# A change to a kernel

A Trainium2 kernel in raw Bass. Each change is traced through the code before it is run; then its result is given, and at the end why.

## The inputs

The reference program's inputs, by name, type and shape:

~~~text
L0_attn_x: float32 [2, 1024, 512]
L0_attn_w_qkv: float32 [3072, 512]
L0_attn_w_o: float32 [512, 2048]
L0_attn_qn_g: float32 [128]
L0_attn_qn_b: float32 [128]
L0_attn_kn_g: float32 [128]
L0_attn_kn_b: float32 [128]
L0_ffn_wq_gate: int32 [1408, 512]
L0_ffn_s_gate: float32 [1408]
L0_ffn_wq_up: int32 [1408, 512]
L0_ffn_s_up: float32 [1408]
L0_ffn_wq_down: int32 [512, 1408]
L0_ffn_s_down: float32 [512]
~~~

## The kernel

This version passes the check below. Parts that the changes do not touch are left out, as marked.

~~~python
from contextlib import ExitStack
import concourse.bass as bass
from concourse import mybir
F32 = mybir.dt.float32
F32R = mybir.dt.float32r
BF16 = mybir.dt.bfloat16
I32 = mybir.dt.int32
ALU = mybir.AluOpType
ACT = mybir.ActivationFunctionType
AX_X = mybir.AxisListType.X
P = 128
B, S, DIM = 2, 1024, 512
H, HKV, D = 16, 4, 128
REP = H // HKV
HID = 1408
EPS = 1e-5
ZERO_POINT = 128.0
KC = DIM // P
NC = HID // P
TILES = B * S // P
TG = 4
TPG = TILES // TG
GTOK = TPG * P
QKV_TILES = (H + 2 * HKV)
NST = S // P
KV_COLS = (REP + 2) * D
QK_COLS = (REP + 1) * D
def ffn_events():
    first = [[] for _ in range(NC)]
    for c in range(NC - 1):
        first[c] = [("g", c + 1), ("u", c + 1), ("d", c + 1)]
# ... lines 32 to 46 left out
def ffn_block(nc, dram, scratch):
# ... lines 48 to 50 left out
    FIRST, MIDDLE, LAST = ffn_events()
    prologue = [("x", t) for t in range(TPG)] + [("g", 0), ("u", 0), ("d", 0)]
    def slots(tg):
        return FIRST if isinstance(tg, int) and tg == 0 else LAST if isinstance(tg, int) and tg == TG - 1 else MIDDLE
    def flat(by_slot):
        return [e for slot in by_slot for e in slot]
    lists = {"pro": prologue, "first": flat(FIRST), "middle": flat(MIDDLE), "last": flat(LAST)}
    def count(events, kinds):
        return sum(e[0] in kinds for e in events)
    def before(tg, kinds):
        if isinstance(tg, int) and tg == 0:
            return count(prologue, kinds)
        return count(prologue, kinds) + count(lists["first"], kinds) + (tg - 1) * count(lists["middle"], kinds)
    RAW = "gudqo"
    STAGED = "qo"
    PRE = "gudx"
    RAW_RING, STAGE_RING, X_RING, H_RING, GU_RING = 2, 2, 2, 2, 3
    ctx = ExitStack()
    with ctx:
        def sb(name, shape, dt=F32):
            return ctx.enter_context(nc.sbuf_tensor(name, shape, dt))
        def sem(name):
            return ctx.enter_context(nc.semaphore(name))
# ... lines 74 to 86 left out
        stats = sb("stats", [P, X_RING, 6])
# ... lines 88 to 93 left out
        prep = ctx.enter_context(nc.psum_tensor("prep", [P, DIM], F32))
        gu = ctx.enter_context(nc.psum_tensor("gu", [P, GU_RING, GTOK], F32))
        y = ctx.enter_context(nc.psum_tensor("y", [P, TPG, DIM], F32))
# ... lines 97 to 121 left out
        def walk(tg):
            seen = []
            for c, events in enumerate(slots(tg)):
                for n, e in enumerate(events):
                    yield c, n, e, list(seen)
                    seen.append(e)
        def prologue_walk():
            for n, e in enumerate(prologue):
                yield 0, n, e, prologue[:n]
        def index(tg, seen, kinds="gudqox"):
            if tg is None:
                return count(seen, kinds)
            return before(tg, kinds) + count(seen, kinds)
        def ring(tg, seen, kinds, n):
            return count(seen, kinds) % n
        def uses(events, kinds, n, slot):
            return len(range(slot, count(events, kinds), n))
        def ring_uses(tg, seen, kinds, n, slot):
            within = uses(seen, kinds, n, slot)
            if tg is None:
                return within
            pro = uses(prologue, kinds, n, slot)
            if isinstance(tg, int) and tg == 0:
                return pro + within
            return (pro + uses(lists["first"], kinds, n, slot) + within
                    + (tg - 1) * uses(lists["middle"], kinds, n, slot))
# ... lines 148 to 163 left out
        def all_walks(engine, body):
            body(None)
            body(0)
            with engine.Fori(1, TG - 1) as tg:
                body(tg)
            body(TG - 1)
        block = ctx.enter_context(nc.Block())
        @block.gpsimd
        def _(pool):
# ... lines 173 to 178 left out
            def rstd_of(n, slot):
                pool.wait_ge(moments_done, n + 1)
                pool.tensor_tensor(veps[:, slot, :], moments[:, slot, 1:2], eps_col[:, :], ALU.add).then_inc(veps_done, 1)
                pool.wait_ge(veps_done, n + 1)
                pool.tensor_tensor(rstd[:, slot, :], veps[:, slot, :], minus_half[:, :], ALU.pow).then_inc(rstd_done, 1)
            def low_of_h(n, s):
                pool.wait_ge(hhi_done, n + 1)
                pool.tensor_tensor(hT[:, s, 1, :], hf[:, s, :], hT[:, s, 0, :], ALU.subtract).then_inc(hlo_done, 1)
            def body(tg):
                events = prologue_walk() if tg is None else walk(tg)
                todo = {}
                for c, n, e, seen in events:
                    todo.setdefault(c, []).append((e, seen))
                for c in range(1 if tg is None else NC):
                    for e, seen in todo.get(c, []):
                        if e[0] == "x":
                            rstd_of(index(tg, seen, "x"), ring(tg, seen, "x", X_RING))
                    if tg is not None:
                        low_of_h(tg * NC + c, c % H_RING)
# ... lines 198 to 224 left out
            def store(tg, e, seen):
                kind, n = e
                if kind in STAGED:
                    slot = ring(tg, seen, STAGED, STAGE_RING)
                    done = 0 if isinstance(tg, int) and tg == 0 else before(tg, kind)
                    out = (wqkvT_out if kind == "q" else woT_out)[done + n]
                    sp.wait_ge(lo_done, index(tg, seen) + 1)
                    sp.dma_start(out, stage[:, slot].bitcast(F32)).then_inc(stage_out[slot], 16)
                if kind == "x" and n == TPG - 1:
                    group = 0 if tg is None else tg + 1
                    sp.wait_ge(lo_done, index(tg, seen) + 1)
                    sp.dma_start(xT_out[group], xT[:, group % 2].bitcast(F32)).then_inc(xT_stored, 16)
            def store_gate(tg, t):
                sp.wait_ge(g_done, tg * TPG + t + 1)
                sp.dma_start(gate_out[tg * TPG + t], gbuf[:, t % 2, :]).then_inc(g_out[t % 2], 16)
            def body(tg):
                events = [(c, e, seen) for c, _, e, seen in (prologue_walk() if tg is None else walk(tg))]
                for k in range(min(2, len(events))):
                    load(tg, *events[k][1:])
                at = 0
                for c in range(1 if tg is None else NC):
                    while at < len(events) and events[at][0] == c:
                        store(tg, *events[at][1:])
                        if at + 2 < len(events):
                            load(tg, *events[at + 2][1:])
                        at += 1
                    if c == 0 and tg is not None and not (isinstance(tg, int) and tg == 0):
                        for t in range(TPG):
                            store_gate(tg - 1, t)
# ... lines 254 to 264 left out
        def destination(tg, e, seen, part):
            kind, n = e
            if kind == "x":
                parity = 0 if tg is None else (tg + 1) % 2
                return xT[:, parity, n, part]
            if kind in "gu":
                return (wgT if kind == "g" else wuT)[:, part, :, n * P:(n + 1) * P]
            if kind == "d":
                return wdT[:, part, n, :].rearrange("p (c n) -> p c n", c=KC)
            return stage[:, ring(tg, seen, STAGED, STAGE_RING), part]
# ... lines 275 to 295 left out
            def silu(tg, c):
                n = tg * NC + c
                act.wait_ge(gate_done, n + 1)
                if c >= H_RING:
                    act.wait_ge(hlo_done, n - H_RING + 1)
                elif not (isinstance(tg, int) and tg == 0):
                    act.wait_ge(hlo_done, tg * NC)
                act.activation(hf[:, c % H_RING, :], gu[:, (2 * c) % GU_RING, :], ACT.Silu,
                               scale=s_col[:, 0, c:c + 1]).then_inc(silu_done, 1)
            def high_of_h(tg, c):
                n = tg * NC + c
                act.wait_ge(h_done, n + 1)
                if c >= H_RING:
                    act.wait_ge(down_done, n - H_RING + 1)
                elif not (isinstance(tg, int) and tg == 0):
                    act.wait_ge(down_done, tg * NC - (1 - c) if c else tg * NC)
                act.copy(hT[:, c % H_RING, 0, :], hf[:, c % H_RING, :]).then_inc(hhi_done, 1)
            def gates(tg):
                for t in range(TPG):
                    act.wait_ge(yscaled, tg * TPG + t + 1)
                    act.activation(gbuf[:, t % 2, :], gbuf[:, t % 2, :], ACT.Silu).then_inc(g_done, 1)
            def body(tg):
                todo = {}
                for c, n, e, seen in (prologue_walk() if tg is None else walk(tg)):
                    todo.setdefault(c, []).append((e, seen))
                if tg is None:
                    for e, seen in todo[0]:
                        high(tg, e, seen)
                    return
                for c in range(NC):
                    events = todo.get(c, [])
                    for k, step in enumerate((lambda: silu(tg, c), lambda: high_of_h(tg, c), lambda: None, lambda: None)):
                        if k < len(events):
                            high(tg, *events[k])
                        step()
                    if c == 0 and not (isinstance(tg, int) and tg == 0):
                        gates(tg - 1)
# ... lines 333 to 335 left out
        def _(dve):
            def ready(tg, e, seen):
                kind, n = e
                if kind in "gud":
# ... lines 340 to 342 left out
                    dve.tensor_scalar(raw[:, slot, :], raw[:, slot, :].bitcast(I32), -ZERO_POINT, None,
                                      ALU.add).then_inc(pre_done, 1)
                if kind == "x":
                    slot = ring(tg, seen, "x", X_RING)
                    k = index(tg, seen, "x")
                    dve.wait_ge(x_in[slot], 16 * (ring_uses(tg, seen, "x", X_RING, slot) + 1))
                    dve.bn_stats(stats[:, slot, :], xin[:, slot, :]).then_inc(stats_done, 1)
                    dve.wait_ge(stats_done, k + 1)
                    dve.tensor_copy(touched[:, :], stats[:, slot, 0:1])
                    dve.bn_aggr(moments[:, slot, :], stats[:, slot, :]).then_inc(moments_done, 1)
                    dve.wait_ge(rstd_done, k + 1)
                    dve.tensor_scalar(xin[:, slot, :], xin[:, slot, :], moments[:, slot, 0:1], rstd[:, slot, :],
                                      ALU.subtract, ALU.mult).then_inc(pre_done, 1)
            def low(tg, e, seen):
                dve.wait_ge(hi_done, index(tg, seen) + 1)
                dve.tensor_tensor(destination(tg, e, seen, 1), bank, destination(tg, e, seen, 0),
                                  ALU.subtract).then_inc(lo_done, 1)
            def gated(tg, c):
                n = tg * NC + c
                dve.wait_ge(up_done, n + 1)
                dve.wait_ge(silu_done, n + 1)
                dve.scalar_tensor_tensor(hf[:, c % H_RING, :], gu[:, (2 * c + 1) % GU_RING, :], s_col[:, 1, c:c + 1],
                                         hf[:, c % H_RING, :], ALU.mult, ALU.mult).then_inc(h_done, 1)
            def scale_y(tg):
                dve.wait_ge(down_done, (tg + 1) * NC)
                for t in range(TPG):
                    if t >= 2 or not (isinstance(tg, int) and tg == 0):
                        dve.wait_ge(g_out[t % 2], 16 * (tg * (TPG // 2) + t // 2))
                    dve.tensor_tensor(gbuf[:, t % 2, :], y[:, t, :], sd_row[:, :], ALU.mult).then_inc(yscaled, 1)
            def body(tg):
                todo = {}
                events = [(c, e, seen) for c, _, e, seen in (prologue_walk() if tg is None else walk(tg))]
                for c, e, seen in events:
                    todo.setdefault(c, []).append((e, seen))
                following = [(e, seen) for _, e, seen in events][1:]
                if tg is None:
                    ready(tg, *todo[0][0])
                    for e, seen in todo[0]:
                        if following:
                            ready(tg, *following.pop(0))
                        low(tg, e, seen)
                    return
                ready(tg, *events[0][1:])
                for c in range(NC):
                    slot_events = todo.get(c, [])
                    for k in range(4):
                        if k < len(slot_events):
                            if following:
                                ready(tg, *following.pop(0))
                            low(tg, *slot_events[k])
                        if k == 1:
                            gated(tg, c)
                    if c == 0 and not (isinstance(tg, int) and tg == 0):
                        scale_y(tg - 1)
# ... lines 397 to 400 left out
        def _(pe):
            pe.wait_ge(ident_ready, 1)
            def turn(tg, e, seen):
                kind, n = e
                if kind in PRE:
# ... lines 406 to 409 left out
                i = index(tg, seen)
                if not (isinstance(i, int) and i == 0):
                    pe.wait_ge(lo_done, i)
                src = xin[:, ring(tg, seen, "x", X_RING), :] if kind == "x" else raw[:, ring(tg, seen, RAW, RAW_RING), :]
# ... lines 414 to 416 left out
            def hidden(tg, c, side):
                w = (wgT, wuT)[side]
                use = 2 * c + side
                if use >= GU_RING:
                    n = tg * NC + (use - GU_RING) // 2
                    pe.wait_ge(silu_done if (use - GU_RING) % 2 == 0 else h_done, n + 1)
                elif not (isinstance(tg, int) and tg == 0):
                    pe.wait_ge(silu_done, tg * NC)
                    pe.wait_ge(h_done, tg * NC)
# ... lines 426 to 432 left out
            def down(tg, c):
                pe.wait_ge(hlo_done, tg * NC + c + 1)
                if c == 0 and not (isinstance(tg, int) and tg == 0):
                    pe.wait_ge(yscaled, tg * TPG)
                for t in range(TPG):
                    for hp, wp in ((0, 0), (0, 1), (1, 0)):
                        last = pe.matmul(y[:, t, :], hT[:, c % H_RING, hp, t * P:(t + 1) * P], wdT[:, wp, c, :],
                                         start=(c == 0 and hp == wp == 0), stop=(c == NC - 1 and hp == 1))
                last.then_inc(down_done, 1)
            def body(tg):
                todo = {}
                for c, n, e, seen in (prologue_walk() if tg is None else walk(tg)):
                    todo.setdefault(c, []).append((e, seen))
                if tg is None:
                    for e, seen in todo[0]:
                        turn(tg, e, seen)
                    pe.wait_ge(lo_done, len(prologue))
                    return
                for c in range(NC):
                    events = todo.get(c, [])
                    if c == 0:
                        pe.wait_ge(lo_done, before(tg, "gudqox"))
                    elif isinstance(tg, int) and tg == 0:
                        pe.wait_ge(lo_done, before(0, "gudqox") + sum(len(s) for s in FIRST[:c]))
                    steps = [lambda: hidden(tg, c, 0), lambda: hidden(tg, c, 1)]
                    if c > 0:
                        steps.append(lambda: down(tg, c - 1))
                    elif not (isinstance(tg, int) and tg == 0):
                        steps.append(lambda: down(tg - 1, NC - 1))
                    else:
                        steps.append(lambda: None)
                    for k, step in enumerate(steps):
                        if k < len(events):
                            turn(tg, *events[k])
                        step()
                    if len(events) > 3:
                        turn(tg, *events[3])
            all_walks(pe, body)
            down(TG - 1, NC - 1)
QT = 4
UNITS = 2 * REP
HALF = NST // 2
HEAD_RING = 4
LAG = 2
PT_RING = 3
MASKED = -3.0e38
def blocks_of(u):
    return QT * (u // REP + 1)
def blocks_before(u):
    return sum(blocks_of(v) for v in range(u))
BLOCKS = blocks_before(UNITS)
FRONT = ()
STAGES = (("qkv", 0), ("norm", 1), ("affine", 2), ("rope", 4), ("turn", 5))
def token_tiles(tiles, at, gap):
    return [(at + gap * m + late, (kind, n)) for m, n in enumerate(tiles) for kind, late in STAGES]
def opening():
    order = {kind: m for m, kind in enumerate(("turn", "rope", "norm", "affine", "qkv"))}
    placed = sorted(token_tiles(range(HALF), 0, 2), key=lambda p: (p[0], order[p[1][0]]))
    return [step for _, step in placed] + [("spare_k",)] + [("S", 0, t) for t in range(QT)] + [("spare_v",)]
def schedule(another):
    order = {kind: m for m, kind in enumerate(("turn", "rope", "norm", "affine", "qkv"))}
    beside = token_tiles(range(HALF, NST), 0, 2)
    first = blocks_before(REP)
    if another:
        beside += token_tiles(range(HALF), first + 1, 4)
    beside += [(first + late, ("out", t)) for t, late in enumerate((3, 4, 6, 7))]
    blocks = [(u, j) for u in range(UNITS) for j in range(blocks_of(u))]
    steps = []
    for k, (u, j) in enumerate(blocks):
        steps.append(("T", u, j))
        here = sorted((step for at, step in beside if at == k), key=lambda e: order.get(e[0], 9))
        steps += [step for step in here if step[0] in FRONT]
        if another and (u, j) == (UNITS - 1, 0):
            steps.append(("spare_k",))
        if u + 1 < UNITS or another:
            where = (0, 0, 1, 1) if blocks_of(u) == QT else (0, 1, 2, 3)
            steps += [("S", (u + 1) % UNITS, t) for t in range(QT) if where[t] == j]
        steps += [step for step in here if step[0] not in FRONT]
        if k >= LAG:
            steps.append(("PV", *blocks[k - LAG]))
            if another and blocks[k - LAG] == (UNITS - 1, HALF - 1):
                steps.append(("spare_v",))
    steps += [("PV", *e) for e in blocks[-LAG:]]
    steps += [("out", QT + t) for t in range(QT)]
    return steps
def attention_block(nc, dram, scratch, out):
    x, cos, ssin, norms = (dram[k] for k in ("x", "cos", "ssin", "norms"))
    xT_in, wqkvT_in, woT_in, gate_in = scratch
    HEADS = REP + 1
    ctx = ExitStack()
    with ctx:
        def sb(name, shape, dt=F32):
            return ctx.enter_context(nc.sbuf_tensor(name, shape, dt))
        def sem(name):
            return ctx.enter_context(nc.semaphore(name))
        wT = sb("wT", [P, 2, KC, KV_COLS], F32R)
        woT = sb("woT", [P, 2, REP, DIM], F32R)
        xt = sb("xt", [P, 2, 2, KC, P], F32R)
        qk = sb("qk", [P, 2, HEADS, S], F32R)
        v = sb("v", [P, 2, NST, D], F32R)
        k_spare = sb("k_spare", [P, 2, HALF * P], F32R)
        v_spare = sb("v_spare", [P, 2, HALF, D], F32R)
        pbuf = sb("pbuf", [P, 2, sum(QT + t + 1 for t in range(QT)) * P])
        pT = sb("pT", [P, PT_RING, 2, QT * P], F32R)
        aT = sb("aT", [P, 2, REP, QT * P], F32R)
        yacc = sb("yacc", [P, NST, DIM])
        cos_sb = sb("cos_sb", [P, NST, D // 2])
        ssin_sb = sb("ssin_sb", [P, NST, D])
        rows = sb("rows", [P, 2, HEADS, D])
        heads = sb("heads", [P, HEAD_RING, QK_COLS])
        rotated = sb("rotated", [P, QK_COLS])
        xg = sb("xg", [P, 2, 2, DIM])
# ... lines 545 to 547 left out
        zeros = sb("zeros", [P, P])
        stats = sb("stats2", [P, 2, HEADS, 6])
        moments = sb("moments2", [P, 2, HEADS, 2])
        veps = sb("veps2", [P, 2, HEADS])
# ... lines 552 to 560 left out
        mask = pbuf[:, 1, 0:P]
        s_ps = ctx.enter_context(nc.psum_tensor("s_ps", [P, 2, S], F32))
        t_ps = ctx.enter_context(nc.psum_tensor("t_ps", [P, 2, QT * P], F32))
        o_ps = ctx.enter_context(nc.psum_tensor("o_ps", [P, 2, QT * P], F32))
        consts_made = sem("consts_made")
        consts_ready = sem("consts_ready")
        tables_in = sem("tables_in")
        rows_ready = sem("rows_ready")
        w_in = sem("w_in")
        wo_in = sem("wo_in")
        xt_in = [sem(f"xt_in{i}") for i in range(2)]
        qkv_done = sem("qkv_done")
        stats_done = sem("stats_done2")
        moments_done = sem("moments_done2")
        veps_done = sem("veps_done2")
        rstd_done = sem("rstd_done2")
        nbias_done = sem("nbias_done")
        norm_done = sem("norm_done")
        vhi_done = sem("vhi_done")
        vlo_done = sem("vlo_done")
        raw_done = sem("raw_done")
        affine_step = sem("affine_step")
        affine_done = sem("affine_done")
        cosed = sem("cosed")
        rope_done = sem("rope_done")
        turned = sem("turned2")
        qkhi_done = sem("qkhi_done")
        qklo_done = sem("qklo_done")
        khi_moved = sem("khi_moved")
        klo_moved = sem("klo_moved")
        v_free = sem("v_free")
        vhi_moved = sem("vhi_moved")
        vlo_moved = sem("vlo_moved")
        s_done = sem("s_done")
        max_done = sem("max_done")
        exp_done = sem("exp_done")
        linv_done = sem("linv_done")
        p_done = sem("p_done")
        pt_turned = sem("pt_turned")
        pthi_done = sem("pthi_done")
        ptlo_done = sem("ptlo_done")
        pv_done = sem("pv_done")
        ahi_done = sem("ahi_done")
# ... lines 604 to 611 left out
        def every_head(engine, body):
            body(-1, True, False)
            for b in range(B):
                with engine.Fori(b * HKV, (b + 1) * HKV - 1) as it:
                    body(it, True, False)
                body((b + 1) * HKV - 1, b + 1 < B, True)
        def steps_of(it, another):
            steps = opening() if isinstance(it, int) and it < 0 else schedule(another)
            held = [("S", 0, QT - 2), ("S", 0, QT - 1)]
            if isinstance(it, int) and it < 0:
                held = [None, None]
            at = 0
            for step in steps:
                slot = last = None
                if step[0] in ("S", "qkv", "turn"):
                    slot, last = at % 2, (held[at % 2], at < 2)
                    held[at % 2] = step
                    at += 1
                yield step, slot, last
        def tile_count(it, n):
            return HALF + it * NST + (n + HALF) % NST
        def s_count(it, u, t):
            return it * (UNITS * QT) + (u * QT + t if u else UNITS * QT + t)
        def cols(t, u):
            return (QT * (u // REP) + t + 1) * P
        def weights(u, t, c0, c1):
            at = sum(QT + s + 1 for s in range(t)) * P
            return pbuf[:, u % 2, at + c0:at + c1]
        def first_col(u, j):
            r = j - QT * (u // REP)
            return min(max(r, 0), 2) * P
        def out_bank(i):
            return 1 if i < QT else i % 2
        def k_place(n, part):
            if n < HALF:
                return k_spare[:, part, n * P:(n + 1) * P]
            return qk[:, part, REP, n * P:(n + 1) * P]
        def v_place(n, part):
            return v_spare[:, part, n, :] if n < HALF else v[:, part, n, :]
        def results_before(it):
            return (it // HKV) * NST
        block = ctx.enter_context(nc.Block())
        @block.sync
        def _(sp):
            def load_w(kv):
                for s, tile in enumerate([kv * REP + h for h in range(REP)] + [H + kv, H + HKV + kv]):
                    sp.dma_start(wT[:, :, :, s * D:(s + 1) * D].bitcast(F32), wqkvT_in[tile]).then_inc(w_in, 16)
            def load_x(it, b, n):
                k = tile_count(it, n)
                if not (isinstance(k, int) and k < 2):
                    sp.wait_ge(qkv_done, k - 1)
                sp.dma_start(xt[:, n % 2].bitcast(F32), xT_in[b * (TG // B) + n // TPG, :, n % TPG]).then_inc(xt_in[n % 2], 16)
# ... lines 664 to 666 left out
            for part in range(2):
                for dst, src in ((rows[:, part, 0:REP, :], norms[part]), (rows[:, part, REP:HEADS, :], norms[2 + part])):
                    sp.dma_start(dst, src.rearrange("(o a d) -> o a d", o=1, a=1).to_broadcast([P, dst.shape[1], D])).then_inc(tables_in, 16)
            sp.dma_start(cos_sb[:, :, :], cos).then_inc(tables_in, 16)
            sp.dma_start(ssin_sb[:, :, :], ssin).then_inc(tables_in, 16)
            load_x(-1, 0, 2)
            load_x(-1, 0, 3)
            def head(it, b, another, final):
                kv = it - b * HKV
                load_x(it, b, HALF)
                load_x(it, b, HALF + 1)
                sp.wait_ge(out_done, 1 + it * NST)
                for h in range(REP):
                    sp.dma_start(woT[:, :, h, :].bitcast(F32), woT_in[kv * REP + h]).then_inc(wo_in, 16)
                load_x(it, b, HALF + 2)
                load_x(it, b, HALF + 3)
                if final:
                    load_result(it, 0)
                    load_result(it, 1)
                if another:
                    sp.wait_ge(qkv_done, tile_count(it, NST - 1) + 1)
                    load_w(0 if final else kv + 1)
                    for n in range(HALF):
                        load_x(it, b + 1 if final else b, n)
                if final:
                    for i in range(NST):
                        k = results_before(it) + i
                        sp.wait_ge(fin_done, k + 1)
                        sp.dma_start(out[k], xg[:, i % 2, 0, :]).then_inc(stored[i % 2], 16)
                        if i + 2 < NST:
                            load_result(it, i + 2)
            def load_result(it, i):
                k = results_before(it) + i
                if k >= 2:
                    sp.wait_ge(stored[i % 2], 16 * (k // 2))
                sp.dma_start(xg[:, i % 2, 0, :], x[k]).then_inc(xg_in[i % 2], 16)
                sp.dma_start(xg[:, i % 2, 1, :], gate_in[k]).then_inc(xg_in[i % 2], 16)
# ... lines 704 to 707 left out
            for i in range(2):
                sp.wait_ge(stored[i], 16 * (B * NST // 2))
        @block.gpsimd
        def _(pool):
            pool.memset(ident[:, :], 0.0).then_inc(consts_made, 1)
            pool.memset(mask, 0.0).then_inc(consts_made, 1)
            pool.memset(zeros[:, :], 0.0).then_inc(consts_made, 1)
            pool.memset(minus_half[:, :], -0.5).then_inc(consts_made, 1)
            pool.memset(minus_one[:, :], -1.0).then_inc(consts_made, 1)
            pool.memset(eps_col[:, :], EPS).then_inc(consts_made, 1)
            pool.wait_ge(consts_made, 6)
            pool.affine_select(out=ident[:, :], in_=ident[:, :], compare_op=ALU.not_equal, fill=1.0,
                               base=0, pattern=[[-1, P]], channel_multiplier=1).then_inc(consts_made, 1)
            pool.affine_select(out=mask, in_=mask, compare_op=ALU.is_ge, fill=MASKED,
                               base=0, pattern=[[-1, P]], channel_multiplier=1).then_inc(consts_made, 1)
            pool.wait_ge(consts_made, 8)
            pool.tensor_copy(identb[:, :], ident[:, :]).then_inc(consts_ready, 1)
            pool.tensor_copy(maskb[:, :], mask).then_inc(consts_ready, 1)
            pool.memset(yacc[:, :, :], 0.0).then_inc(yzero, 1)
            pool.wait_ge(rows_ready, 2)
            def body(it, another, final):
                for (kind, *a), _, _ in steps_of(it, another):
                    if kind == "qkv":
                        n, = a
                        k = tile_count(it, n)
                        pool.wait_ge(moments_done, k + 1)
                        if not (isinstance(k, int) and k < 2):
                            pool.wait_ge(norm_done, k - 1)
                        pool.tensor_tensor(veps[:, n % 2, :], moments[:, n % 2, :, 1],
                                           eps_col[:, :].to_broadcast([P, HEADS]), ALU.add).then_inc(veps_done, 1)
                        pool.wait_ge(veps_done, k + 1)
                        pool.tensor_tensor(rstd[:, n % 2, :], veps[:, n % 2, :],
                                           minus_half[:, :].to_broadcast([P, HEADS]), ALU.pow).then_inc(rstd_done, 1)
                    if kind == "affine":
                        n, = a
                        k = tile_count(it, n)
                        y = heads[:, n % HEAD_RING, :].rearrange("p (h d) -> p h d", d=D)
                        pool.wait_ge(norm_done, k + 1)
                        pool.tensor_tensor(y, y, rows[:, 0], ALU.mult).then_inc(affine_step, 1)
                        pool.wait_ge(affine_step, 2 * k + 1)
                        pool.tensor_tensor(y, y, rows[:, 1], ALU.add).then_inc(affine_step, 1)
                        pool.wait_ge(affine_step, 2 * k + 2)
                        if not (isinstance(k, int) and k < 1):
                            pool.wait_ge(rope_done, k)
                        y = heads[:, n % HEAD_RING, :].rearrange("p (h s d) -> p h s d", s=2, d=D // 2)
                        r = rotated[:, :].rearrange("p (h s d) -> p h s d", s=2, d=D // 2)
                        for s in range(2):
                            sine = ssin_sb[:, n:n + 1, s * (D // 2):(s + 1) * (D // 2)].to_broadcast([P, HEADS, D // 2])
                            last = pool.tensor_tensor(r[:, :, s, :], y[:, :, 1 - s, :], sine, ALU.mult)
                        last.then_inc(affine_done, 1)
                    if kind == "S":
                        u, t = a
                        k = s_count(it, u, t)
                        pool.wait_ge(exp_done, k + 1)
                        pool.tensor_tensor(linv[:, u % 2, t:t + 1], lsum[:, u % 2, t:t + 1], minus_one[:, :],
                                           ALU.pow).then_inc(linv_done, 1)
                        pool.wait_ge(linv_done, k + 1)
                        w = weights(u, t, 0, cols(t, u))
                        pool.tensor_tensor(w, w, linv[:, u % 2, t:t + 1].to_broadcast([P, cols(t, u)]),
                                           ALU.mult).then_inc(p_done, 1)
            every_head(pool, body)
        @block.scalar
        def _(act):
            def body(it, another, final):
                for (kind, *a), slot, _ in steps_of(it, another):
                    if kind == "qkv":
                        n, = a
                        k = tile_count(it, n)
                        act.wait_ge(qkv_done, k + 1)
                        act.copy(v_place(n, 0), s_ps[:, slot, QK_COLS:KV_COLS]).then_inc(vhi_done, 1)
                        if not (isinstance(k, int) and k < HEAD_RING):
                            act.wait_ge(turned, k - HEAD_RING + 1)
                        act.copy(heads[:, n % HEAD_RING, :], s_ps[:, slot, 0:QK_COLS]).then_inc(raw_done, 1)
                    if kind == "norm":
                        n, = a
                        k = tile_count(it, n)
                        act.wait_ge(nbias_done, k + 1)
                        for h in range(HEADS):
                            y = heads[:, n % HEAD_RING, h * D:(h + 1) * D]
                            last = act.activation(y, y, ACT.Identity, bias=nbias[:, n % 2, h:h + 1], scale=rstd[:, n % 2, h:h + 1])
                        last.then_inc(norm_done, 1)
                    if kind == "turn":
                        n, = a
                        act.wait_ge(turned, tile_count(it, n) + 1)
                        src = s_ps[:, slot, 0:QK_COLS].rearrange("p (h t) -> p h t", t=P)
                        act.copy(qk[:, 0, 0:REP, n * P:(n + 1) * P], src[:, 0:REP, :])
                        act.copy(k_place(n, 0), src[:, REP, :]).then_inc(qkhi_done, 1)
                    if kind == "spare_k":
                        act.wait_ge(qkhi_done, tile_count(it, HALF - 1) + 1)
                        if not (isinstance(it, int) and it < 0):
                            act.wait_ge(s_done, s_count(it, UNITS - 1, QT - 1) + 1)
                        act.copy(qk[:, 0, REP, 0:HALF * P], k_spare[:, 0, :]).then_inc(khi_moved, 1)
                    if kind == "spare_v":
                        act.wait_ge(vhi_done, tile_count(it, HALF - 1) + 1)
                        if not (isinstance(it, int) and it < 0):
                            act.wait_ge(v_free, it + 1)
                        act.copy(v[:, 0, 0:HALF, :], v_spare[:, 0]).then_inc(vhi_moved, 1)
                    if kind == "S":
                        u, t = a
                        act.wait_ge(max_done, s_count(it, u, t) + 1)
                        act.activation(weights(u, t, 0, cols(t, u)), s_ps[:, slot, 0:cols(t, u)], ACT.Exp,
                                       bias=nmax[:, u % 2, t:t + 1], scale=1.0,
                                       accum_out=lsum[:, u % 2, t:t + 1]).then_inc(exp_done, 1)
                    if kind == "T":
                        u, j = a
                        k, c = blocks_before(u) + j, first_col(u, j)
                        act.wait_ge(pt_turned, it * BLOCKS + k + 1)
                        act.copy(pT[:, k % PT_RING, 0, c:], t_ps[:, k % 2, c:]).then_inc(pthi_done, 1)
                    if kind == "PV" and a[1] == blocks_of(a[0]) - 1:
                        u = a[0]
                        act.wait_ge(pv_done, it * UNITS + u + 1)
                        act.copy(aT[:, 0, u % REP, :], o_ps[:, u % 2, :]).then_inc(ahi_done, 1)
            act.wait_ge(consts_ready, 2)
            every_head(act, body)
        @block.vector
        def _(dve):
            dve.sem_inc(added, 1)
            dve.wait_ge(tables_in, 96)
            for part in range(2):
                dve.tensor_scalar(rows[:, part, 0:REP, :], rows[:, part, 0:REP, :], D ** -0.5, None,
                                  ALU.mult).then_inc(rows_ready, 1)
            dve.wait_ge(yzero, 1)
            def body(it, another, final):
                for (kind, *a), slot, _ in steps_of(it, another):
                    if kind == "qkv":
                        n, = a
                        k = tile_count(it, n)
                        dve.wait_ge(vhi_done, k + 1)
                        dve.wait_ge(raw_done, k + 1)
                        dve.tensor_tensor(v_place(n, 1), s_ps[:, slot, QK_COLS:KV_COLS], v_place(n, 0),
                                          ALU.subtract).then_inc(vlo_done, 1)
                        for h in range(HEADS):
                            last = dve.bn_stats(stats[:, n % 2, h, :], heads[:, n % HEAD_RING, h * D:(h + 1) * D])
                        last.then_inc(stats_done, 1)
                        dve.wait_ge(stats_done, k + 1)
                        dve.tensor_copy(touched[:, :], stats[:, n % 2, HEADS - 1, 0:1])
                        for h in range(HEADS):
                            last = dve.bn_aggr(moments[:, n % 2, h, :], stats[:, n % 2, h, :])
                        last.then_inc(moments_done, 1)
                    if kind == "norm":
                        n, = a
                        k = tile_count(it, n)
                        dve.wait_ge(rstd_done, k + 1)
                        if not (isinstance(k, int) and k < 2):
                            dve.wait_ge(norm_done, k - 1)
                        dve.scalar_tensor_tensor(nbias[:, n % 2, :], moments[:, n % 2, :, 0], -1.0, rstd[:, n % 2, :],
                                                 ALU.mult, ALU.mult).then_inc(nbias_done, 1)
                    if kind == "rope":
                        n, = a
                        k = tile_count(it, n)
                        y = heads[:, n % HEAD_RING, :]
                        dve.wait_ge(affine_done, k + 1)
                        dve.tensor_tensor(y.rearrange("p (h d) -> p h d", d=D // 2), y.rearrange("p (h d) -> p h d", d=D // 2),
                                          cos_sb[:, n:n + 1, :].to_broadcast([P, 2 * HEADS, D // 2]), ALU.mult).then_inc(cosed, 1)
                        dve.wait_ge(cosed, k + 1)
                        dve.tensor_tensor(y, y, rotated[:, :], ALU.add).then_inc(rope_done, 1)
                    if kind == "turn":
                        n, = a
                        dve.wait_ge(qkhi_done, tile_count(it, n) + 1)
                        src = s_ps[:, slot, 0:QK_COLS].rearrange("p (h t) -> p h t", t=P)
                        here = qk[:, :, 0:REP, n * P:(n + 1) * P]
                        dve.tensor_tensor(here[:, 1], src[:, 0:REP, :], here[:, 0], ALU.subtract)
                        dve.tensor_tensor(k_place(n, 1), src[:, REP, :], k_place(n, 0), ALU.subtract).then_inc(qklo_done, 1)
                    if kind == "spare_k":
                        dve.wait_ge(qklo_done, tile_count(it, HALF - 1) + 1)
                        if not (isinstance(it, int) and it < 0):
                            dve.wait_ge(s_done, s_count(it, UNITS - 1, QT - 1) + 1)
                        dve.tensor_copy(qk[:, 1, REP, 0:HALF * P], k_spare[:, 1, :]).then_inc(klo_moved, 1)
                    if kind == "spare_v":
                        dve.wait_ge(vlo_done, tile_count(it, HALF - 1) + 1)
                        if not (isinstance(it, int) and it < 0):
                            dve.wait_ge(v_free, it + 1)
                        dve.tensor_copy(v[:, 1, 0:HALF, :], v_spare[:, 1]).then_inc(vlo_moved, 1)
                    if kind == "S":
                        u, t = a
# ... lines 883 to 896 left out
                    if kind == "out":
                        i, = a
                        dve.wait_ge(out_done, 1 + it * NST + i + 1)
                        dve.tensor_tensor(yacc[:, i, :], yacc[:, i, :], o_ps[:, out_bank(i), :], ALU.add).then_inc(added, 1)
                        if final:
                            k = results_before(it) + i
                            dve.wait_ge(added, 1 + it * NST + i + 1)
                            dve.wait_ge(xg_in[i % 2], 32 * (k // 2 + 1))
                            dve.tensor_tensor(yacc[:, i, :], yacc[:, i, :], xg[:, i % 2, 1, :], ALU.mult).then_inc(gated, 1)
                            dve.wait_ge(gated, k + 1)
                            dve.tensor_tensor(xg[:, i % 2, 0, :], yacc[:, i, :], xg[:, i % 2, 0, :], ALU.add).then_inc(fin_done, 1)
                            if another:
                                dve.wait_ge(fin_done, k + 1)
                                dve.memset(yacc[:, i, :], 0.0)
            every_head(dve, body)
        @block.tensor
        def _(pe):
            pe.sem_inc(out_done, 1)
            pe.wait_ge(consts_ready, 2)
            def wait_for_slot(it, last):
                step, earlier = last
                if step is None:
                    return
                kind, *a = step
                it = it - 1 if earlier else it
                if kind == "S":
                    pe.wait_ge(exp_done, s_count(it, *a) + 1)
                if kind == "qkv":
                    pe.wait_ge(vlo_done, tile_count(it, *a) + 1)
                if kind == "turn":
                    pe.wait_ge(qklo_done, tile_count(it, *a) + 1)
            def body(it, another, final):
                for (kind, *a), slot, last_use in steps_of(it, another):
                    if slot is not None:
                        wait_for_slot(it, last_use)
                    if kind == "qkv":
                        n, = a
                        k = tile_count(it, n)
                        if n == 0:
                            pe.wait_ge(w_in, (it + 2) * (16 * (REP + 2)))
                        pe.wait_ge(xt_in[n % 2], (it * (NST // 2) + HALF // 2 + ((n + HALF) % NST) // 2 + 1) * 16)
                        for c in range(KC):
                            for xp, wp in ((0, 0), (0, 1), (1, 0)):
                                lhs = xt[:, n % 2, xp, c, :]
                                first, final_one = c == 0 and xp == wp == 0, c == KC - 1 and xp == 1
                                pe.matmul(s_ps[:, slot, 0:REP * D], lhs, wT[:, wp, c, 0:REP * D], start=first, stop=final_one)
                                last = pe.matmul(s_ps[:, slot, REP * D:KV_COLS], lhs, wT[:, wp, c, REP * D:],
                                                 start=first, stop=final_one)
                        last.then_inc(qkv_done, 1)
                    if kind == "turn":
                        n, = a
                        pe.wait_ge(rope_done, tile_count(it, n) + 1)
                        for h in range(HEADS):
                            last = pe.transpose(s_ps[:, slot, h * P:(h + 1) * P], heads[:, n % HEAD_RING, h * D:(h + 1) * D], ident[:, :])
                        last.then_inc(turned, 1)
                    if kind == "S":
                        u, t = a
                        h, i = u % REP, QT * (u // REP) + t
                        if u == 0 and t == 0:
                            pe.wait_ge(qklo_done, tile_count(it, HALF - 1) + 1)
                            pe.wait_ge(khi_moved, it + 2)
                            pe.wait_ge(klo_moved, it + 2)
                        if u == REP:
                            pe.wait_ge(qklo_done, tile_count(it, HALF + t) + 1)
                        wide = -(-cols(t, u) // 256) * 256
                        for c0 in range(0, wide, 512):
                            c1 = min(wide, c0 + 512)
                            masked = c0 <= i * P < c1
                            for n, (qp, kp) in enumerate(((0, 0), (0, 1), (1, 0))):
                                last = pe.matmul(s_ps[:, slot, c0:c1], qk[:, qp, h, i * P:(i + 1) * P], qk[:, kp, REP, c0:c1],
                                                 start=n == 0, stop=n == 2 and not masked)
                            if masked:
                                last = pe.matmul(s_ps[:, slot, i * P:(i + 1) * P], identb[:, :], maskb[:, :],
                                                 start=False, stop=True)
                        last.then_inc(s_done, 1)
                    if kind == "T":
                        u, j = a
                        k = blocks_before(u) + j
                        if j == 0:
                            pe.wait_ge(p_done, it * UNITS * QT + (u + 1) * QT)
                        if k >= 2:
                            pe.wait_ge(ptlo_done, it * BLOCKS + k - 1)
                        for t in range(first_col(u, j) // P, QT):
                            seen = j <= QT * (u // REP) + t
                            src = weights(u, t, j * P, (j + 1) * P) if seen else zeros[:, :]
                            last = pe.transpose(t_ps[:, k % 2, t * P:(t + 1) * P], src, ident[:, :])
                        last.then_inc(pt_turned, 1)
                    if kind == "PV":
# ... lines 985 to 987 left out
                        if j == 0:
                            if u == 0:
                                pe.wait_ge(added, 1 + it * NST)
                                pe.wait_ge(vhi_moved, it + 1)
                                pe.wait_ge(vlo_moved, it + 1)
                            if u == REP + 1:
                                pe.wait_ge(added, 1 + it * NST + QT)
                            if u >= 2:
                                pe.wait_ge(alo_done, it * UNITS + u - 1)
                        for n, (vp, pp) in enumerate(((0, 0), (0, 1), (1, 0))):
                            last = pe.matmul(o_ps[:, u % 2, c:], v[:, vp, j, :], pT[:, k % PT_RING, pp, c:],
                                             start=j == 0 and n == 0, stop=j == blocks_of(u) - 1 and n == 2)
                        if j == blocks_of(u) - 1:
                            last.then_inc(pv_done, 1)
                        elif (u, j) == (UNITS - 1, HALF - 1):
                            last.then_inc(v_free, 1)
                    if kind == "out":
# ... lines 1005 to 1008 left out
                        elif i < QT:
                            pe.wait_ge(added, 1 + it * NST + i)
                        elif i == QT:
                            pe.wait_ge(alo_done, it * UNITS + UNITS)
                        elif i >= QT + 2:
                            pe.wait_ge(added, 1 + it * NST + i - 1)
                        t = i % QT
                        for h in range(REP):
# ... lines 1017 to 1021 left out
INPUTS = {"x": "L0_attn_x", "wqkv": "L0_attn_w_qkv", "wo": "L0_attn_w_o", "wg": "L0_ffn_wq_gate",
          "wu": "L0_ffn_wq_up", "wd": "L0_ffn_wq_down", "sg": "L0_ffn_s_gate", "su": "L0_ffn_s_up",
          "sd": "L0_ffn_s_down", "qg": "L0_attn_qn_g", "qb": "L0_attn_qn_b", "kg": "L0_attn_kn_g", "kb": "L0_attn_kn_b"}
NORMS = ("qg", "qb", "kg", "kb")
def build_program(nc, t, out):
    xT = nc.dram_tensor("xT_scratch", [TG, P, TPG, 2, KC, P], F32, kind="Internal").ap()
    wqkvT = nc.dram_tensor("wqkvT_scratch", [QKV_TILES, P, 2, KC, P], F32, kind="Internal").ap()
    woT = nc.dram_tensor("woT_scratch", [H, P, 2, KC, P], F32, kind="Internal").ap()
    gate = nc.dram_tensor("gate_scratch", [TILES, P, DIM], F32, kind="Internal").ap()
# ... lines 1031 to 1044 left out
def kernel(**inputs):
# ... lines 1046 to 1056 left out
    handles = {k: nc.dram_tensor(f"in_{k}", a.shape, mybir.dt.from_np(a.dtype), kind="ExternalInput").ap()
               for k, a in arrays.items()}
    out = nc.dram_tensor("out_x", (B, S, DIM), F32, kind="ExternalOutput").ap()
# ... lines 1060 to 1063 left out
~~~

## The check

Each version is built for the chip and then run in the instruction-level simulator with its race detector on. The run must end, and the outputs must be finite and agree with the reference within bounds. A version can fail by a data race, a semaphore race, a deadlock, NaN or inf, wrong values, a read of memory that it has not written, or a refusal by the build. The simulator fills memory that was never written with NaN and refuses most reads of bytes that still belong to an earlier tile.

## Change 1, to the kernel above

~~~diff
--- before.py
+++ after.py
@@ -481,33 +481,40 @@
 def blocks_before(u):
     return sum(blocks_of(v) for v in range(u))
 BLOCKS = blocks_before(UNITS)
-FRONT = ()
-STAGES = (("qkv", 0), ("norm", 1), ("affine", 2), ("rope", 4), ("turn", 5))
+STAGES = (("qkv", 0), ("stats", 1), ("norm", 2), ("affine", 3), ("rope", 5), ("turn", 6))
+ORDER = {kind: m for m, kind in enumerate(("turn", "rope", "norm", "affine", "stats", "qkv"))}
+SECOND_AT, SECOND_GAP = 0, 2
+FIRST_AT, FIRST_GAP = 17, 4
+OUT_AT = (3, 4, 6, 7)
 def token_tiles(tiles, at, gap):
     return [(at + gap * m + late, (kind, n)) for m, n in enumerate(tiles) for kind, late in STAGES]
 def opening():
-    order = {kind: m for m, kind in enumerate(("turn", "rope", "norm", "affine", "qkv"))}
-    placed = sorted(token_tiles(range(HALF), 0, 2), key=lambda p: (p[0], order[p[1][0]]))
+    placed = sorted(token_tiles(range(HALF), 0, 2), key=lambda p: (p[0], ORDER[p[1][0]]))
     return [step for _, step in placed] + [("spare_k",)] + [("S", 0, t) for t in range(QT)] + [("spare_v",)]
+def maxima_first(steps):
+    steps, at = list(steps), 0
+    while at + 1 < len(steps):
+        if steps[at][0][0] == "T" and steps[at + 1][0][0] == "S":
+            steps[at], steps[at + 1] = steps[at + 1], steps[at]
+        at += 1
+    return steps
 def schedule(another):
-    order = {kind: m for m, kind in enumerate(("turn", "rope", "norm", "affine", "qkv"))}
-    beside = token_tiles(range(HALF, NST), 0, 2)
+    beside = token_tiles(range(HALF, NST), SECOND_AT, SECOND_GAP)
     first = blocks_before(REP)
     if another:
-        beside += token_tiles(range(HALF), first + 1, 4)
-    beside += [(first + late, ("out", t)) for t, late in enumerate((3, 4, 6, 7))]
+        beside += token_tiles(range(HALF), FIRST_AT, FIRST_GAP)
+    beside += [(first + late, ("out", t)) for t, late in enumerate(OUT_AT)]
     blocks = [(u, j) for u in range(UNITS) for j in range(blocks_of(u))]
     steps = []
     for k, (u, j) in enumerate(blocks):
         steps.append(("T", u, j))
-        here = sorted((step for at, step in beside if at == k), key=lambda e: order.get(e[0], 9))
-        steps += [step for step in here if step[0] in FRONT]
+        here = sorted((step for at, step in beside if at == k), key=lambda e: ORDER.get(e[0], 9))
         if another and (u, j) == (UNITS - 1, 0):
             steps.append(("spare_k",))
         if u + 1 < UNITS or another:
             where = (0, 0, 1, 1) if blocks_of(u) == QT else (0, 1, 2, 3)
             steps += [("S", (u + 1) % UNITS, t) for t in range(QT) if where[t] == j]
-        steps += [step for step in here if step[0] not in FRONT]
+        steps += here
         if k >= LAG:
             steps.append(("PV", *blocks[k - LAG]))
             if another and blocks[k - LAG] == (UNITS - 1, HALF - 1):
@@ -579,7 +586,8 @@
         vhi_done = sem("vhi_done")
         vlo_done = sem("vlo_done")
         raw_done = sem("raw_done")
-        affine_step = sem("affine_step")
+        scaled = sem("scaled")
+        shifted = sem("shifted")
         affine_done = sem("affine_done")
         cosed = sem("cosed")
         rope_done = sem("rope_done")
@@ -727,7 +735,7 @@
             pool.wait_ge(rows_ready, 2)
             def body(it, another, final):
                 for (kind, *a), _, _ in steps_of(it, another):
-                    if kind == "qkv":
+                    if kind == "stats":
                         n, = a
                         k = tile_count(it, n)
                         pool.wait_ge(moments_done, k + 1)
@@ -742,11 +750,9 @@
                         n, = a
                         k = tile_count(it, n)
                         y = heads[:, n % HEAD_RING, :].rearrange("p (h d) -> p h d", d=D)
-                        pool.wait_ge(norm_done, k + 1)
-                        pool.tensor_tensor(y, y, rows[:, 0], ALU.mult).then_inc(affine_step, 1)
-                        pool.wait_ge(affine_step, 2 * k + 1)
-                        pool.tensor_tensor(y, y, rows[:, 1], ALU.add).then_inc(affine_step, 1)
-                        pool.wait_ge(affine_step, 2 * k + 2)
+                        pool.wait_ge(scaled, k + 1)
+                        pool.tensor_tensor(y, y, rows[:, 1], ALU.add).then_inc(shifted, 1)
+                        pool.wait_ge(shifted, k + 1)
                         if not (isinstance(k, int) and k < 1):
                             pool.wait_ge(rope_done, k)
                         y = heads[:, n % HEAD_RING, :].rearrange("p (h s d) -> p h s d", s=2, d=D // 2)
@@ -828,7 +834,7 @@
                                   ALU.mult).then_inc(rows_ready, 1)
             dve.wait_ge(yzero, 1)
             def body(it, another, final):
-                for (kind, *a), slot, _ in steps_of(it, another):
+                for (kind, *a), slot, _ in maxima_first(steps_of(it, another)):
                     if kind == "qkv":
                         n, = a
                         k = tile_count(it, n)
@@ -836,6 +842,9 @@
                         dve.wait_ge(raw_done, k + 1)
                         dve.tensor_tensor(v_place(n, 1), s_ps[:, slot, QK_COLS:KV_COLS], v_place(n, 0),
                                           ALU.subtract).then_inc(vlo_done, 1)
+                    if kind == "stats":
+                        n, = a
+                        k = tile_count(it, n)
                         for h in range(HEADS):
                             last = dve.bn_stats(stats[:, n % 2, h, :], heads[:, n % HEAD_RING, h * D:(h + 1) * D])
                         last.then_inc(stats_done, 1)
@@ -852,6 +861,11 @@
                             dve.wait_ge(norm_done, k - 1)
                         dve.scalar_tensor_tensor(nbias[:, n % 2, :], moments[:, n % 2, :, 0], -1.0, rstd[:, n % 2, :],
                                                  ALU.mult, ALU.mult).then_inc(nbias_done, 1)
+                    if kind == "affine":
+                        n, = a
+                        y = heads[:, n % HEAD_RING, :].rearrange("p (h d) -> p h d", d=D)
+                        dve.wait_ge(norm_done, tile_count(it, n) + 1)
+                        dve.tensor_tensor(y, y, rows[:, 0], ALU.mult).then_inc(scaled, 1)
                     if kind == "rope":
                         n, = a
                         k = tile_count(it, n)
@@ -957,7 +971,7 @@
                             pe.wait_ge(khi_moved, it + 2)
                             pe.wait_ge(klo_moved, it + 2)
                         if u == REP:
-                            pe.wait_ge(qklo_done, tile_count(it, HALF + t) + 1)
+                            pe.wait_ge(qklo_done, tile_count(it, HALF + (t | 1)) + 1)
                         wide = -(-cols(t, u) // 256) * 256
                         for c0 in range(0, wide, 512):
                             c1 = min(wide, c0 + 512)
~~~

### Trace

**Step 1. Hunks in order.**
- Schedule tables: `FRONT` goes, a `"stats"` stage is added, and norm, affine, rope and turn move one block later. `ORDER`, `FIRST_AT = 17` and `OUT_AT` become module names. `maxima_first` is new.
- Semaphores: `affine_step` becomes `scaled` and `shifted`.
- Pool: the veps/rstd work moves from `"qkv"` to `"stats"`. The multiply by `rows[:, 0]` leaves Pool.
- DVE: it iterates `maxima_first(steps_of(...))`. bn_stats/bn_aggr move to `"stats"`. A new `"affine"` multiply reads `rows[:, 0]` and writes `heads`.
- PE: the `u == REP` wait uses `HALF + (t | 1)`.

**Step 2. Constants.** `blocks_before(REP)` is 4 * 4 = 16, so `FIRST_AT = 17` equals the old `first + 1`. `OUT_AT` is the old tuple. BLOCKS is 16 + 32 = 48. Inputs to qkv and out keep their positions; only the later stages move.

**Step 3. Stage positions.** For second-half tile m (n = 4 + m), qkv is at 2m, stats 2m+1, norm 2m+2, affine 2m+3, rope 2m+5 and turn 2m+6. The turns of tiles 4..7 fall at 6, 8, 10, 12. First-half tiles have qkv at 17, 21, 25, 29 and turn at 23, 27, 31, 35. In the opening, turns fall at 6..12, then `spare_k` and four S steps follow. `spare_k` in a body is at (7,0), k = 40, after 35.

**Step 4. Does the slot parity survive?** The opening has 4 qkv, 4 turn and 4 S, 12 uses, so S(0,2) takes slot 0 and S(0,3) slot 1. A body with `another` has 32 S + 8 qkv + 8 turn = 48 uses, and S(0,0..3) at k = 40..43 come last. Both match `held = [("S", 0, QT - 2), ("S", 0, QT - 1)]`.

**Step 5. Is K ready for S at u = 4?** These steps run in u = 3's blocks with `where = (0, 0, 1, 1)`: t = 0, 1 at k = 12 and t = 2, 3 at k = 13. For t = 0, cols is 640 and wide 768, which reads key tiles 0..5. The wait is for tile HALF + 1 = 5, turned at 8. For t = 2, cols is 896 and wide 1024, so tile 7 is needed; `2 | 1` = 3 gives tile 7. Its turn is at k = 12, placed before S(4,2) at k = 13. S(4,0) at k = 12 precedes that turn but does not wait for it. There is no cycle, and the old under-wait on wide columns is gone.

**Step 6. What does `maxima_first` reorder?** After a swap T sits at `at+1` and can swap again, so T moves past every directly following S. At k = 0 DVE sees S(1,0), S(1,1), T(0,0), then qkv(4), which stops the bubble. At k = 1, stats(4) stops it. From k = 2, a PV follows at the latest. At k = 40 `spare_k` sits behind T, so nothing moves. Slots were computed inside `steps_of` beforehand and travel in the tuple.

**Step 7. Can the swap deadlock?** DVE's maximum for S needs `s_done`, which needs PE past T(k). PE's T(k) waits for `ptlo_done` at `it * BLOCKS + k - 1`, meaning T(k-2), which DVE has already finished. At j == 0 it also waits for `p_done` of unit u, whose maxima were in an earlier unit's steps. PE's S waits on the slot holder two uses back, an earlier step for DVE. ACT runs T(k) from `pt_turned`, then exp from `max_done`. DVE's later T(k) needs only `pthi_done`. Every edge points back. The DVE bodies for S and T are left out in part (883 to 896); the verdict rests on the waits that peers print.

**Step 8. Is a buffer exposed by the swap?** pT slot k % 3 is rewritten by ACT after `pt_turned` for T(k). PE issued PV(k-3) before T(k), and the Trainium skill's TensorE page says matmuls complete in program order, so the old pT reads are over. pbuf half (u+1) % 2 is written by exp after S(u+1), behind the T steps of u-1 on PE. DVE's position relative to T does not carry either order.

**Step 9. Statistics split.** DVE waits for `raw_done` k+1 in qkv(k), earlier in its stream than bn_stats in stats(k). That wait remains before the s_ps subtraction too, so `vlo_done` still releases the slot after both ACT copies. stats slot n % 2 is read only by DVE, after `stats_done` k+1. moments for tile k+2 are written at 2m+5; DVE's norm(k) at 2m+2 waited for `rstd_done` k+1, so Pool has read moments(k), and nbias(k) was issued before the bn_stats of tile k+2, whose `stats_done` k+3 DVE waits for ahead of bn_aggr.

**Step 10. rstd and nbias rings.** Pool in stats(k) waits for `norm_done` k-1, so ACT finished norm(k-2), itself behind `nbias_done`. Both readers of rstd(k-2) are through. nbias keeps its own `norm_done` k-1 wait.

**Step 11. Affine chain.** First trip, k = tile_count(-1, 0) = 4 - 8 + 4 = 0: ACT normalises heads slot 0 and raises `norm_done` to 1; DVE multiplies and raises `scaled` to 1; Pool adds after `scaled` 1, raises `shifted` to 1 and waits for it, then writes rotated. At k = 1 Pool waits for `rope_done` 1. Here affine(m-1) and rope(m-2) share position 2m+1, and `ORDER` puts rope first. rope(m-2) needs `affine_done` from Pool's affine(m-2) at 2m-1. No cycle. A middle head's tile 0 has k = 4 + 8 it + 4, and all counters grow by one per tile, eight per head. The last head runs only tiles 4..7 and consumes the same counts. Each semaphore has one incrementing engine.

**Step 12. Who wrote `rows[:, 0]` before DVE reads it?** DMA filled all of rows; DVE waited for `tables_in` 96 = 6 * 16. DVE then scaled heads 0..3 itself. The Trainium skill's VectorE page warns that DRAIN does not make same-engine read-after-write safe. The new read waits for `norm_done`, which follows `rstd_done` from Pool, and Pool passed `pool.wait_ge(rows_ready, 2)` before any body. The scaling is therefore complete through the chain. Shapes are both [128, 5, 128], in SBUF, fp32, legal for DVE.

**Step 13. heads reuse with the longer pipeline.** ACT's qkv(k) waits for `turned` k-3, tile k-4. That turn is at 2(m-4)+6 = 2m-2 on PE, before qkv at 2m. Four buffers still suffice, with turn(m-3) even preceding qkv(m) at the same position. The later turns of first-half tiles end at 35, well after the S reads of query tiles 0..3 at k ≤ 9, and the PE stream orders them.

**Step 14. Weighing.** No printed wait lacks a producer, and no moved access loses its order. The riskiest new access is DVE's read of `rows[:, 0]` and in-place write of heads, closed by `dve.wait_ge(norm_done, tile_count(it, n) + 1)` with Pool's `rows_ready` wait behind it. Next is the swapped T/S order, closed by the backward-pointing `ptlo_done` wait. The forecast is a pass, with the remainder for the left-out DVE lines.

Verdict before the run: it passes the check (chance of passing: 90 in 100).

### Result

The version passed the check.

## Why change 1 passed

A near version failed with a data race:

~~~text
RaceCondition: Single-core race (core 0)
READ(qk) without proper synchronization with prior op WRITE(qk) which is Activation instruction #300, but this READ is only synchronized with Activation instructions through #298.
Prior Instruction I-5415 : ACT TensorCopy out=[dt.float32r@qk_set+4992:[[10240, 128], [1, 128]]] in=[dt.float32@s_ps_set+1536:[[2048, 128], [1, 128]]]  update:S[qkhi_done]++1
Current Instruction I-9434 :  PE Matmult out=[dt.float32@s_ps_set+512:[[2048, 128], [1, 512]]] in=[dt.float32r@qk_set+4608:[[10240, 128], [1, 512]], dt.float32r@qk_set+768:[[10240, 128], [1, 128]]] start_tensor_calc=True stop_tensor_calc=False tile_size=(128, 128) tile_position=(0, 0) 
~~~

From that version to this one:

~~~diff
--- before.py
+++ after.py
@@ -972,5 +972,5 @@
                             pe.wait_ge(klo_moved, it + 2)
                         if u == REP:
-                            pe.wait_ge(qklo_done, tile_count(it, HALF + t) + 1)
+                            pe.wait_ge(qklo_done, tile_count(it, HALF + (t | 1)) + 1)
                         wide = -(-cols(t, u) // 256) * 256
                         for c0 in range(0, wide, 512):
~~~

The weakest place is K for unit `u == REP`. S(4,2) computes `cols` = 7 * 128 = 896, rounds it to `wide` = 1024, and so reads key tiles 0 to 7. The later `("turn", 6)` puts the turn of tile 7 at block 12, after S(4,0) and S(4,1). S(4,2) follows at block 13.

The line that keeps it right is `pe.wait_ge(qklo_done, tile_count(it, HALF + (t | 1)) + 1)`. For t = 2 it waits for tile 7, and DVE raises `qklo_done` only after `qkhi_done`, so both parts are written.

The near version waits for tile 6. Its message fits exactly: the ACT write at qk+4992 is 4096 + 7 * 128, K tile 7. The PE read at qk+4608 covers columns 512 to 1023, with queries at 768 = tile 6, so this is S(4,2).

The passing kernel had the same short wait. There tile 7 turned at block 11, and S(4,1) reused its slot, so `wait_for_slot` waited for that turn's `qklo_done` before S(4,2). After the shift, S(4,2) inherits the slot of S(4,1), and only S(4,3) inherits the turn's. The rule that a read must be ordered after the write comes from the message; the spans come from the code.

On a chip. No chip run of this version is shown, and a pass in the simulator leaves that open.

The trace in hindsight. The forecast was right. Step 5 decided it: it found that t = 2 reads up to tile 7 and that `2 | 1` waits for that tile. It did not show the slot wait that covered the earlier kernel, and step 14 named other accesses as riskiest.

Step 13 is false in "That turn is at 2(m-4)+6 = 2m-2". With m from 0 to 3, the tile four back is always in another group: its turn was at 6 to 12, or at 23 to 35 of the previous head. The order still holds.

Step 7 rested partly on left-out DVE lines for S and T; the pass settles in the simulator that the swap neither hangs nor races.

To carry over. When pipeline stages shift against readers that round their span up, recompute the highest tile each reader touches and check that an explicit wait covers it, because a slot-reuse wait that covered it before may move to a later step.
